# A change to a kernel

A Trainium2 kernel in raw Bass. Each change is traced through the code before it is run; then its result is given, and at the end why.

## The kernel

This version passes the check below. Parts that the changes do not touch are left out, as marked.

~~~python
from contextlib import ExitStack
import concourse.bass as bass
from concourse import mybir
F32 = mybir.dt.float32
BF16 = mybir.dt.bfloat16
I32 = mybir.dt.int32
ALU = mybir.AluOpType
ACT = mybir.ActivationFunctionType
AX_X = mybir.AxisListType.X
PE_ENGINE = mybir.EngineType.PE
P = 128
H = 32
PIECE = 125
BATCH = 25
U = 16
EPS = 1e-5
LOG_P = 7
def ceil_div(a, b):
    return -(-a // b)
def build(nc, x, src, dst, edge_attr, edge_type, W_in, b_in, W_h0, b_h0, W_h1, b_h1, W_out, b_out,
          Ws, Wa, weight, w_comp, out):
    N, D = x.shape
    E = src.shape[0]
    B, _, DO = weight.shape
    R = w_comp.shape[0]
    WINDOWS = ceil_div(N, P)
    LAST = N - (WINDOWS - 1) * P
    CHUNKS = E // P
    PAIRS = CHUNKS + WINDOWS - 1
    TRIPS = ceil_div(PAIRS, 2 * U)
    BLOCKS = ceil_div(2 * U * TRIPS, P)
    PAIR_COLS = BLOCKS * P
    PIECES = CHUNKS // PIECE
    GROUPS = ceil_div(WINDOWS, 4)
    ROW2 = DO + 1
    BANK = 512
    WB = BANK // H
    ACC_BANKS = ceil_div(WINDOWS, WB)
# ... lines 39 to 50 stand in the diff
        ctx.enter_context(nc.allow_non_contiguous_dma(reason="small tiles, node rows of 64 bytes"))
        def sb(name, shape, dt=F32):
            return ctx.enter_context(nc.sbuf_tensor(name, shape, dt))
# ... lines 54 to 69 stand in the diff
        vecs = sb("vecs", [P, 3, D])
        wcomp_t = sb("wcomp_t", [B, R])
        bases = sb("bases", [B, D, DO])
        wrel_rows = sb("wrel_rows", [R, D, DO])
        wrel = sb("wrel", [D, R * DO])
        pair_data = sb("pair_data", [P, 4, PAIR_COLS])
        idx1 = pair_data[:, 0, :].bitcast(I32)
        dst_rel = pair_data[:, 1, :]
        idx2 = pair_data[:, 2, :].bitcast(I32)
        e_edge = pair_data[:, 3, :]
        pair_w = sb("pair_w", [1, PAIR_COLS], I32)
        staged = sb("staged", [P, 2, U], I32)
        onehot = sb("onehot", [P, 2, U, P])
        rows1 = sb("rows1", [P, 2, U, H])
# ... lines 84 to 94 stand in the diff
        rnew = sb("rnew", [P, WINDOWS])
        stat = sb("stat", [P, WINDOWS])
        src_part = sb("src_part", [P, WINDOWS])
        dst_part = sb("dst_part", [P, WINDOWS])
        h_in = sb("h_in", [P, 2, D])
        h_t = sb("h_t", [D, 2, P])
        ybuf = sb("ybuf", [P, 2, R, ROW2])
        scratch = pair_data[:, :, :].rearrange("p a b -> p (a b)")
        used = [0]
        def carve(n, dt=F32):
            words = n if dt != BF16 else ceil_div(n, 2)
            v = scratch[:, used[0]:used[0] + words]
            used[0] += words
            assert used[0] <= 4 * PAIR_COLS
            return v if dt == F32 else v.bitcast(dt)
        attr = carve(2 * PIECE * D).rearrange("p (a k f) -> p a k f", a=2, k=PIECE)
        prod = carve(PIECE * D).rearrange("p (k f) -> p k f", k=PIECE)
        src_p = carve(2 * PIECE, I32).rearrange("p (a k) -> p a k", a=2)
        typ_p = carve(2 * PIECE, I32).rearrange("p (a k) -> p a k", a=2)
# ... lines 114 to 136 stand in the diff
        win_128 = sb("win_128", [P, BLOCKS])
        win_c = sb("win_c", [P, BLOCKS])
        win_t = sb("win_t", [BLOCKS, P], I32)
# ... lines 140 to 147 left out
        ps = ctx.enter_context(nc.psum_tensor("ps", [P, 8, BANK], F32))
        ps_flat = ps[:, :, :].rearrange("p b n -> p (b n)")
        acc = ps_flat[:, 0:WINDOWS * H].rearrange("p (w f) -> p w f", f=H)
        tally = ps[:, 7, 0:WINDOWS]
        s_const = sem("constants_made")
        s_iota = sem("iotas_made")
        s_w = sem("weights_loaded")
        s_bd_zero = sem("blockdiag_zeroed")
        s_bd = sem("blockdiag_loaded")
# ... lines 157 to 167 left out
        s_rec = [sem(f"records_made_{h}") for h in range(2)]
        s_rec_st = [sem(f"records_stored_{h}") for h in range(2)]
        s_hot = [sem(f"src_onehots_made_{h}") for h in range(2)]
        s_hot_used = [sem(f"src_onehots_used_{h}") for h in range(2)]
# ... lines 172 to 182 left out
        s_srt_oh = sem("sort_onehots_made")
        s_srt_ps = sem("sort_ranks_in_psum")
        s_srt_pos = sem("sort_places_ready")
# ... lines 186 to 194 stand in the diff
        s_wt = sem("pair_windows_copied")
        s_wt_st = sem("pair_windows_stored")
        s_wt_ld = sem("pair_windows_loaded")
# ... lines 198 to 204 left out
        s_feat = sem("features_ready")
        s_ft_ps = sem("features_turned")
        s_ft = sem("features_turned_copied")
        s_lin = sem("linear_in_psum")
        s_act = sem("group_of_table_made")
        s_tab = sem("node_table_stored")
        s_idx = [sem(f"indices_staged_{h}") for h in range(2)]
        s_rows = [[sem(f"rows_gathered_{l}_{h}") for h in range(2)] for l in range(5)]
        s_oh = [sem(f"dst_onehots_made_{h}") for h in range(2)]
        s_msg = [sem(f"messages_made_{h}") for h in range(2)]
        s_mm = [sem(f"rows_summed_{h}") for h in range(2)]
        s_acc = sem("sums_complete")
        s_norm = sem("first_norm_done")
        s_hin = sem("window_staged")
        s_ht_ps = sem("window_turned")
        s_ht = sem("window_turned_copied")
        s_y_ps = [[sem(f"relation_products_{k}_in_psum_{h}") for h in range(2)] for k in range(3)]
        s_ycp_a = [sem(f"relation_rows_copied_by_act_{h}") for h in range(2)]
        s_ycp_v = [sem(f"relation_rows_copied_by_dve_{h}") for h in range(2)]
        s_y_st = [sem(f"relation_rows_stored_{h}") for h in range(2)]
        s_begun = sem("gathers_begun")
        s_store = sem("stores_begun")
        s_fin = sem("result_ready")
        s_done = sem("result_stored")
        HALVES = (0, 1)
# ... lines 230 to 235 left out
        def pieces(eng, step):
            with eng.Fori(0, PIECES // 2) as i:
                for h in HALVES:
                    step(i, h, (i * 2 + h) * PIECE)
            step(PIECES // 2, 0, (PIECES - 1) * PIECE)
# ... lines 241 to 246 stand in the diff
            v_flat = weight.rearrange("b i o -> (b i o)").rearrange("(i b o) -> b i o", i=D, b=B)
            sp.dma_start(bases[:, :, :], v_flat).then_inc(s_w, 16)
            sp.dma_start(dst_all, dst_grid).then_inc(s_dst, 16)
            sp.wait_ge(s_x0, 1)
# ... lines 251 to 277 stand in the diff
            sp.wait_ge(s_wrel_sb, 1)
            sp.dma_start(wrel_dram.rearrange("(i r) o -> r i o", i=D), wrel_rows[:, :, :]).then_inc(s_wrel_st, 16)
# ... lines 280 to 318 stand in the diff
            sp.dma_start(out[0:FULL, :].rearrange("(w p) f -> p w f", p=P), x0[:, 0:WINDOWS - 1, :]
                         ).then_inc(s_done, 16)
            sp.dma_start(out[FULL:N, :], x0[0:LAST, WINDOWS - 1, :]).then_inc(s_done, 16)
            sp.wait_ge(s_done, 32)
        @block.gpsimd
        def _(pool):
            pool.iota(iota[:, :], [[1, P]], base=0, channel_multiplier=0,
                      allow_small_or_imprecise_dtypes=True).then_inc(s_iota, 1)
            pool.iota(pcol[:, :], [[0, 1]], base=0, channel_multiplier=1,
# ... lines 328 to 342 stand in the diff
                    pool.indirect_dma_start(rec_sorted, bass.IndirectOffsetOnAxis(ap=srt_pos_i[:, 0:1], axis=0),
                                            srt_rec[:, :], None).then_inc(s_srt_out, 16)
            pool.wait_ge(s_cidx, 1)
            rec_rows = rec.rearrange("(c e) f -> c (e f)", e=P)
            for b in range(BLOCKS):
                if b >= 2:
                    pool.wait_ge(s_turn, b - 1)
                pool.indirect_dma_start(gath[:, b % 2, :, :].rearrange("p e f -> p (e f)"), None, rec_rows,
                                        bass.IndirectOffsetOnAxis(ap=chunk_i[:, b:b + 1], axis=0)
                                        ).then_inc(s_gath[b % 2], 16)
            for l in range(5):
# ... lines 354 to 368 stand in the diff
                                                    bass.IndirectOffsetOnAxis(ap=staged[:, h, u:u + 1], axis=0)
                                                    ).then_inc(s_rows[l][h], 16)
        @block.vector
        def _(v):
            state = {"sem": s_dve, "base": 0, "n": 0, "sq": 0}
            def link(ins):
                state["n"] += 1
                ins.then_inc(state["sem"], 1)
                v.wait_ge(state["sem"], state["base"] + state["n"])
            def steps(i, n, c0):
                state["base"], state["n"] = i * n + c0, 0
            def after(c):
# ... lines 381 to 392 stand in the diff
            v.wait_ge(s_w, 64)
            v.tensor_copy(wa_wide[:, :, :], wide(wa_col[:, :, None], P)).then_inc(s_wide, 1)
            v.wait_ge(s_vec_ps, 1)
            v.tensor_copy(vecs[:, :, :].rearrange("p a f -> p (a f)"), ps[:, 0, 0:3 * D]).then_inc(s_vec, 1)
            v.wait_ge(s_vec, 1)
            v.wait_ge(s_wrel_ps, 1)
            v.tensor_copy(wrel_rows[:, :, :].rearrange("r i o -> r (i o)"), ps[0:R, 1, 0:D * DO]).then_inc(s_wrel_sb, 1)
            LINKS = 2
            v.wait_ge(s_dst, 48)
# ... lines 402 to 408 stand in the diff
                link(v.tensor_scalar(lo_hi[:, 1, :], src_p[:, h, :], LOG_P, None, ALU.logical_shift_right))
                v.tensor_copy(lo_b[:, 0:PIECE], lo_hi[:, 0, :])
                v.tensor_copy(hi_b[:, 0:PIECE], lo_hi[:, 1, :])
                v.tensor_reduce(rec_p[:, h, :, 3], prod, AX_X, ALU.add)
                link(v.scalar_tensor_tensor(out=rec_p[:, h, :, 0], in0=lo_hi[:, 0, :], scalar=float(WINDOWS),
                                            in1=lo_hi[:, 1, :], op0=ALU.mult, op1=ALU.add))
                v.scalar_tensor_tensor(out=rec_p[:, h, :, 2], in0=rec_p[:, h, :, 0], scalar=float(R),
                                       in1=typ_p[:, h, :], op0=ALU.mult, op1=ALU.add).then_inc(s_rec[h], 1)
# ... lines 417 to 428 stand in the diff
            link(v.tensor_scalar(win_all.bitcast(I32), dst_all, LOG_P, None, ALU.logical_shift_right))
            link(v.tensor_copy(win_f, win_all.bitcast(I32)))
            link(v.tensor_tensor(junk[:, 1:CHUNKS], win_f[:, 1:CHUNKS], win_f[:, 0:CHUNKS - 1], ALU.is_lt))
            link(v.tensor_reduce(small[:, 0:1], junk[:, 1:CHUNKS], AX_X, ALU.add))
            link(v.tensor_scalar(edge_pair[:, :], edge_pair[:, :], LOG_P, None, ALU.logical_shift_right))
            link(v.tensor_tensor(small[:, 1:2], edge_pair[:, 0:1], edge_pair[:, 1:2], ALU.is_gt))
            v.tensor_tensor(small[:, 2:3], small[:, 0:1], small[:, 1:2], ALU.add).then_inc(s_viol, 1)
            v.wait_ge(s_viol_ps, 1)
            v.tensor_scalar(small_i[:, 0:1], ps[:, 0, 0:1], 0.0, None, ALU.is_gt).then_inc(s_flag, 1)
            def rsqrt(dest, value):
                state["sq"] += 1
                value.then_inc(s_sq_in, 1)
                v.wait_ge(s_sq, state["sq"])
# ... lines 442 to 450 left out
            with v.If(unsorted):
                with v.Fori(0, WINDOWS) as w:
                    steps(w, 1, c0)
                    link(v.tensor_scalar(junk, win_f, iota[:, bass.ds(w, 1)], None, ALU.is_equal, ALU.add,
                                         accum_out=count[:, bass.ds(w, 1)]))
# ... lines 456 to 463 left out
                with v.Fori(0, CHUNKS) as k:
                    steps(k, SORT_LINKS, c1)
                    v.tensor_scalar(srt_oh[:, :], iota[:, 0:WINDOWS], win_f[:, bass.ds(k, 1)], None,
                                    ALU.is_equal).then_inc(s_srt_oh, 1)
                    v.wait_ge(s_srt_ps, k + 1)
                    link(v.tensor_tensor(srt_sum[:, :], ps[:, 0, 0:WINDOWS], carry[:, :], ALU.add))
                    link(v.tensor_tensor(srt_tmp[:, :], srt_sum[:, :], srt_oh[:, :], ALU.mult))
                    link(v.tensor_reduce(srt_pos[:, :], srt_tmp[:, :], AX_X, ALU.add))
                    link(v.tensor_tensor(carry[:, :], ps[:, 1, 0:WINDOWS], carry[:, :], ALU.add))
# ... lines 473 to 486 stand in the diff
            v.tensor_scalar(win_c[:, :], win_of[:, :], float(WINDOWS - 1), None, ALU.min).then_inc(s_winc, 1)
            v.wait_ge(s_winc, 1)
            v.wait_ge(s_wt_ps, 1)
            v.tensor_copy(win_t[:, :], ps[0:BLOCKS, 2, 0:P]).then_inc(s_wt, 1)
            def copy_turned(b):
                cols = slice(b * P, (b + 1) * P)
                v.wait_ge(s_turn, b + 1)
                v.tensor_copy(idx1[:, cols], ps[:, 3 + b % 2, 0:P])
                v.tensor_copy(dst_rel[:, cols], ps[:, 3 + b % 2, P:2 * P]).then_inc(s_out_v, 1)
            for b in range(BLOCKS):
                v.wait_ge(s_gath[b % 2], 16 * (b // 2 + 1))
                v.tensor_scalar(gath[:, b % 2, :, 1], gath[:, b % 2, :, 1], win_128[:, b:b + 1], None,
                                ALU.subtract).then_inc(s_rel, 1)
                if b:
                    copy_turned(b - 1)
# ... lines 502 to 535 stand in the diff
                for k in range(ACC_BANKS):
                    w0, w1 = k * WB, min(WINDOWS, (k + 1) * WB)
                    last = v.tensor_tensor(feat[:, w0:w1, :], acc[:, w0:w1, :],
                                           rcv[:, w0:w1, None].to_broadcast((P, w1 - w0, H)), ALU.mult)
                if l < 3:
                    last.then_inc(s_feat, 1)
                else:
                    link(last)
            z, sq = feat[:, 0:WINDOWS, 0:D], table[:, 0:WINDOWS, 0:D]
            def layer_norm(dest):
                link(v.tensor_reduce(stat[:, :], z, AX_X, ALU.add))
                link(v.tensor_scalar(stat[:, :], stat[:, :], 1.0 / D, None, ALU.mult))
                link(v.tensor_tensor(z, z, wide(stat[:, :, None], D), ALU.subtract))
                link(v.tensor_tensor(sq, z, z, ALU.mult))
                link(v.tensor_reduce(stat[:, :], sq, AX_X, ALU.add))
# ... lines 551 to 560 stand in the diff
            last.then_inc(s_norm, 1)
# ... lines 562 to 586 stand in the diff
                    v.tensor_tensor(msg[:, h, :, 0:DO], rows2[:, h, :, 0:DO], wide(coef[:, h, :, None], DO),
                                    ALU.mult).then_inc(s_msg[h], 1)
            v.wait_ge(s_acc, 5)
            for k in range(ACC_BANKS):
                w0, w1 = k * WB, min(WINDOWS, (k + 1) * WB)
                last = v.tensor_tensor(z[:, w0:w1, :], acc[:, w0:w1, DO:2 * DO],
                                       dst_part[:, w0:w1, None].to_broadcast((P, w1 - w0, DO)), ALU.mult)
            link(last)
            for k in range(ACC_BANKS):
# ... lines 596 to 605 stand in the diff
            sqrt(1)
            for b in range(BLOCKS):
                act.wait_ge(s_turn, b + 1)
                cols = slice(b * P, (b + 1) * P)
# ... lines 610 to 640 stand in the diff
            last.then_inc(s_vec_ps, 1)
            pe.matmul(ps[0:R, 1, 0:D * DO], wcomp_t[:, :], bases[:, :, :].rearrange("b i o -> b (i o)"),
# ... lines 643 to 648 left out
            def piece(i, h, col):
                per = PIECE // BATCH
                for q in range(per):
# ... lines 652 to 658 stand in the diff
            add_zero(tally, False).then_inc(s_hist, 1)
            pe.wait_ge(s_viol, 1)
            pe.matmul(ps[:, 0, 0:1], ones[:, :], small[:, 2:3], start=True, stop=True).then_inc(s_viol_ps, 1)
            pe.wait_ge(s_flag, 1)
            unsorted = pe.value_load(small_i[0:1, 0:1], min_val=0, max_val=1)
            with pe.If(unsorted):
                pe.wait_ge(s_cnt, 1)
                pe.matmul(ps[:, 0, 0:WINDOWS], ones[:, :], count[:, :], start=True, stop=True).then_inc(s_cnt_ps, 1)
                with pe.Fori(0, CHUNKS) as k:
                    pe.wait_ge(s_srt_oh, k + 1)
# ... lines 669 to 674 stand in the diff
                pe.wait_ge(s_rel, b + 1)
                if b >= 2:
                    pe.wait_ge(s_out_a, b - 1)
                    pe.wait_ge(s_out_v, b - 1)
                for f in range(4):
                    bank, col = 3 + b % 2 + 2 * (f // 2), f % 2 * P
                    last = pe.transpose(ps[:, bank, col:col + P], gath[:, b % 2, :, f], ident[:, :])
                last.then_inc(s_turn, 1)
# ... lines 683 to 695 stand in the diff
                if l == 0:
                    add_zero(tally, True)
                with pe.Fori(0, TRIPS) as i:
                    for h in HALVES:
                        pe.wait_ge(s_oh[h], i + (l * TRIPS + 1))
                        made(i, h)
                        for u in range(0, U, 4):
# ... lines 703 to 706 left out
                            for k in range(4):
# ... lines 708 to 711 left out
                                last = pe.matmul(ps_flat[:, bass.ds(windows[k] * H, H)], hot, source[:, h, u + k, :],
                                                 start=False, stop=False, skip_group_check=True)
                        last.then_inc(s_mm[h], 1)
                if l == 0:
                    add_zero(tally, False)
                for k in range(ACC_BANKS):
                    last = add_zero(ps[:, k, :], False)
                last.then_inc(s_acc, 1)
# ... lines 720 to 757 stand in the diff
          "L0_gnn_W_h1": "W_h1", "L0_gnn_b_h1": "b_h1", "L0_gnn_W_out": "W_out", "L0_gnn_b_out": "b_out",
          "L1_gnn_Ws": "Ws", "L1_gnn_Wa": "Wa", "L1_gnn_weight": "weight", "L1_gnn_w_comp": "w_comp"}
# ... lines 760 to 774 left out
~~~

## The check

Each version is built for the chip and then run in the instruction-level simulator with its race detector on. The run must end, and the outputs must be finite and agree with the reference within bounds. A version can fail by a data race, a semaphore race, a deadlock, NaN or inf, wrong values, a read of memory that it has not written, or a refusal by the build. The simulator fills memory that was never written with NaN and refuses most reads of bytes that still belong to an earlier tile. The race detector takes semaphore waits and drains, with what follows from them, as order. Queue order serves between TensorE's matmuls and transposes, except in the row-tile case below; on another engine it does not order a compute instruction's write after an earlier compute instruction's read, whatever the distance. It also counts as data races, when nothing orders them, two engines on one PSUM bank and 32-partition quadrant, reads included; two matmuls from different row tiles of one tiling mode into one bank and quadrant; and two Pool instructions in which different Q7 cores both read or both write the same 16 partitions, the cores being counted from each operand's start partition. A wait on an engine's compute instruction covers its earlier compute instructions. Most reads of SBUF or PSUM bytes last written under another tensor's name are refused, padding included.

## Change 1, to the kernel above

~~~diff
--- before.py
+++ after.py
@@ -39,12 +39,12 @@
     CQ = 25
     CP = CHUNKS // CQ
     assert E == P * CHUNKS and CHUNKS == PIECE * PIECES and PIECES % 2 == 1 and CHUNKS == CP * CQ
-    assert D == DO == 16 and ACC_BANKS <= 7 and WINDOWS <= P and R * DO == 3 * 480 and WINDOWS % 2 == 0
+    assert 2 * U * (TRIPS + 1) <= PAIR_COLS and D == DO == 16 and ACC_BANKS <= 7 and WINDOWS <= P and R * DO == 3 * 480 and WINDOWS % 2 == 0
     tab1 = nc.dram_tensor("node_table", (P * WINDOWS, H), F32).ap()
     tab2 = nc.dram_tensor("node_relation_table", (P * WINDOWS * R, ROW2), F32).ap()
     rec = nc.dram_tensor("edge_records", (E, 4), F32).ap()
     rec_sorted = nc.dram_tensor("edge_records_sorted", (E, 4), F32).ap()
-    keys_dram = nc.dram_tensor("chunk_keys", (CHUNKS,), F32).ap()
+    first_dram = nc.dram_tensor("chunk_first_dst", (CHUNKS,), F32).ap()
     pairw_dram = nc.dram_tensor("pair_windows", (BLOCKS, P), I32).ap()
     wrel_dram = nc.dram_tensor("relation_weights", (D * R, DO), F32).ap()
     with ExitStack() as ctx:
@@ -54,16 +54,16 @@
         def sem(name):
             return ctx.enter_context(nc.semaphore(name))
         iota = sb("iota", [P, P])
-        iota_b = sb("iota_b", [P, P], BF16)
+        iota_b = sb("iota_b", [P, P, BATCH], BF16)
         pcol = sb("pcol", [P, 1])
         ident = sb("ident", [P, P])
         ones = sb("ones", [P, P])
         before = sb("before", [P, P])
         zero_row = sb("zero_row", [1, BANK])
         pair_no = sb("pair_no", [P, BLOCKS])
-        chunk_no = sb("chunk_no", [P, CQ])
+        win_start = sb("win_start", [P, 1])
         blockdiag = sb("blockdiag", [P, 4, P])
-        bias = sb("bias", [P, 4, 4, H])
+        bias = sb("bias", [P, 4, H])
         ws_sb = sb("ws_sb", [DO, D])
         wa_col = sb("wa_col", [DO, 3])
         wa_wide = sb("wa_wide", [DO, 3, P])
@@ -84,11 +84,11 @@
         rows2 = sb("rows2", [P, 2, U, ROW2])
         coef = sb("coef", [P, 2, U])
         msg = sb("msg", [P, 2, U, H])
-        x0 = sb("x0", [P, WINDOWS, D])
+        x0 = sb("x0", [P, WINDOWS + 1, D])
         feat = sb("feat", [P, 4 * GROUPS, H])
         table = sb("table", [P, 4 * GROUPS, H])
-        feat_t = sb("feat_t", [P, 2, P])
-        pre = sb("pre", [P, 4, H])
+        feat_t = sb("feat_t", [P, 2, BANK])
+        pre = sb("pre", [P, 2, WB, H])
         snd = sb("snd", [P, WINDOWS])
         rcv = sb("rcv", [P, WINDOWS])
         root = sb("root", [P, WINDOWS])
@@ -114,23 +114,26 @@
         lo_hi = carve(2 * PIECE, I32).rearrange("p (a k) -> p a k", a=2)
         lo_b = carve(PIECE + 1, BF16)
         hi_b = carve(PIECE + 1, BF16)
-        oh_lo = carve(2 * BATCH * P, BF16).rearrange("p (a k n) -> p a k n", a=2, k=BATCH)
+        oh_lo = carve(2 * BATCH * P, BF16).rearrange("p (a n k) -> p a n k", a=2, k=BATCH)
         oh_hi = ybuf[:, :, :, :].rearrange("p a r f -> p (a r f)")[:, 0:BATCH * WINDOWS].bitcast(BF16).rearrange(
-            "p (a k n) -> p a k n", a=2, k=BATCH)
+            "p (a n k) -> p a n k", a=2, k=BATCH)
         rec_p = table[:, :, :].rearrange("p w f -> p (w f)")[:, 0:2 * PIECE * 4].rearrange(
             "p (a k f) -> p a k f", a=2, k=PIECE)
         one_hots = onehot[:, :, :, :].rearrange("p a u n -> p (a u n)")
         dst_all = feat[:, :, :].rearrange("p w f -> p (w f)")[:, 0:CHUNKS].bitcast(I32)
-        keys = one_hots[:, 0:CHUNKS]
+        first_all = one_hots[:, 0:CHUNKS]
         win_all = scratch[:, 0:CHUNKS]
         win_f = scratch[:, CHUNKS:2 * CHUNKS]
         junk = scratch[:, 2 * CHUNKS:3 * CHUNKS]
+        start_le = scratch[:, 2 * CHUNKS:2 * CHUNKS + BLOCKS * (WINDOWS - 1)].rearrange("p (b w) -> p b w", b=BLOCKS)
         gath = sb("gath", [P, 2, P, 4])
         edge_pair = sb("edge_pair", [P, 2], I32)
         small = sb("small", [P, 8])
         small_i = sb("small_i", [P, 2], I32)
         first = sb("first", [P, CQ])
-        first_i = sb("first_i", [P, CQ], I32)
+        starts = sb("starts", [P, 1])
+        start_diag = sb("start_diag", [P, P])
+        start_row = sb("start_row", [P, WINDOWS])
         chunk_of = sb("chunk_of", [P, BLOCKS])
         chunk_i = sb("chunk_i", [P, BLOCKS], I32)
         win_of = sb("win_of", [P, BLOCKS])
@@ -186,9 +189,11 @@
         s_srt_out = sem("sort_records_scattered")
         s_srt_cp = sem("sorted_records_copied")
         s_first = sem("first_dst_loaded")
-        s_key = sem("chunk_keys_made")
-        s_key_st = sem("chunk_keys_stored")
-        s_key_ld = sem("chunk_keys_spread")
+        s_key_st = sem("first_dst_stored")
+        s_key_ld = sem("first_dst_spread")
+        s_diag = sem("window_starts_on_diagonal")
+        s_start_ps = sem("window_starts_spread")
+        s_le = sem("window_starts_compared")
         s_cidx = sem("pair_chunks_ready")
         s_winc = sem("pair_windows_ready")
         s_wt_ps = sem("pair_windows_turned")
@@ -241,6 +246,9 @@
         block = ctx.enter_context(nc.Block())
         @block.sync
         def _(sp):
+            for h in HALVES:
+                sp.sem_inc(s_rec_st[h], 16)
+                sp.sem_inc(s_y_st[h], 16)
             sp.dma_start(ws_sb[:, :], Ws).then_inc(s_w, 16)
             sp.dma_start(wa_col[:, :], Wa.rearrange("a (k o) -> o (a k)", o=DO)).then_inc(s_w, 16)
             sp.dma_start(wcomp_t[:, :], w_comp.rearrange("r b -> b r")).then_inc(s_w, 16)
@@ -251,27 +259,26 @@
             sp.dma_start(edge_pair[0:P - 1, 0:1], dst_grid[0:P - 1, CHUNKS - 1:CHUNKS]).then_inc(s_dst, 16)
             sp.dma_start(edge_pair[0:P - 1, 1:2], dst_grid[1:P, 0:1]).then_inc(s_dst, 16)
             def piece(i, h, col):
-                sp.wait_ge(s_rec[h], i)
+                sp.wait_ge(s_rec[h], i + 1)
                 sp.dma_start(src_p[:, h, :], src_grid[:, bass.ds(col, PIECE)]).then_inc(s_piece[h], 16)
                 sp.dma_start(typ_p[:, h, :], typ_grid[:, bass.ds(col, PIECE)]).then_inc(s_piece[h], 16)
                 sp.dma_start(attr[:, h, :, :], attr_grid[:, bass.ds(col, PIECE), :]).then_inc(s_piece[h], 16)
                 if h == 0:
                     return
                 for g in HALVES:
-                    sp.wait_ge(s_rec[g], i + 1)
+                    sp.wait_ge(s_rec[g], i + 2)
                     sp.sem_inc(s_store, 1)
                     sp.dma_start(rec_grid[:, bass.ds((i * 2 + g) * PIECE, PIECE), :],
                                  rec_p[:, g, :, :]).then_inc(s_rec_st[g], 16)
             pieces(sp, piece)
-            sp.wait_ge(s_rec[0], PIECES // 2 + 1)
+            sp.wait_ge(s_rec[0], PIECES // 2 + 2)
             sp.dma_start(rec_grid[:, (PIECES - 1) * PIECE:, :], rec_p[:, 0, :, :]).then_inc(s_rec_st[0], 16)
             for l, (w, b) in enumerate(((W_in, b_in), (W_h0, b_h0), (W_h1, b_h1), (W_out, b_out))):
                 k, n = w.shape
                 for q in range(4):
                     sp.wait_ge(s_bd_zero, 1)
                     sp.dma_start(blockdiag[H * q:H * q + k, l, H * q:H * q + n], w).then_inc(s_bd, 16)
-                    sp.dma_start(bias[:, l, q, 0:n],
-                                 b.rearrange("(a n) -> a n", a=1).to_broadcast((P, n))).then_inc(s_bd, 16)
+                sp.dma_start(bias[:, l, 0:n], b.rearrange("(a n) -> a n", a=1).to_broadcast((P, n))).then_inc(s_bd, 16)
             sp.dma_start(x0[:, 0:WINDOWS - 1, :],
                          x[0:FULL, :].rearrange("(w p) f -> p w f", p=P)).then_inc(s_x, 16)
             sp.dma_start(x0[0:LAST, WINDOWS - 1, :], x[FULL:N, :]).then_inc(s_x, 16)
@@ -280,39 +287,39 @@
             sp.wait_ge(s_wrel_st, 16)
             sp.dma_start(wrel[:, :].rearrange("i (r o) -> i r o", r=R),
                          wrel_dram.rearrange("(r i) o -> i r o", i=D)).then_inc(s_wrel, 16)
-            sp.wait_ge(s_rec_st[0], 16 * (PIECES // 2 + 1))
-            sp.wait_ge(s_rec_st[1], 16 * (PIECES // 2))
+            sp.wait_ge(s_rec_st[0], 16 * (PIECES // 2 + 2))
+            sp.wait_ge(s_rec_st[1], 16 * (PIECES // 2 + 1))
             sp.wait_ge(s_flag, 1)
             unsorted = sp.value_load(small_i[0:1, 0:1], min_val=0, max_val=1)
             with sp.If(unsorted):
                 with sp.Fori(0, CHUNKS) as k:
-                    sp.wait_ge(s_srt_out, k * 16)
+                    sp.wait_ge(s_srt_out, k * 16 + 16)
                     sp.dma_start(srt_rec[:, :], rec_grid[:, bass.ds(k, 1), :].rearrange("p k f -> p (k f)")
                                  ).then_inc(s_srt_in, 16)
-                sp.wait_ge(s_srt_out, 16 * CHUNKS)
+                sp.wait_ge(s_srt_out, 16 * CHUNKS + 16)
                 sp.dma_start(rec.rearrange("(p k) f -> p (k f)", p=P),
                              rec_sorted.rearrange("(p k) f -> p (k f)", p=P)).then_inc(s_srt_cp, 16)
                 sp.wait_ge(s_srt_cp, 16)
             sp.dma_start(first[0:CP, :], rec.rearrange("(p q r) f -> p q r f", q=CQ, r=P)[:, :, 0, 1]
                          ).then_inc(s_first, 16)
-            sp.wait_ge(s_key, 1)
-            sp.dma_start(keys_dram.rearrange("(p q) -> p q", q=CQ), first[0:CP, :]).then_inc(s_key_st, 16)
+            sp.wait_ge(s_first, 16)
+            sp.dma_start(first_dram.rearrange("(p q) -> p q", q=CQ), first[0:CP, :]).then_inc(s_key_st, 16)
             sp.wait_ge(s_key_st, 16)
-            sp.dma_start(keys, keys_dram.rearrange("(a c) -> a c", a=1).to_broadcast((P, CHUNKS))
+            sp.dma_start(first_all, first_dram.rearrange("(a c) -> a c", a=1).to_broadcast((P, CHUNKS))
                          ).then_inc(s_key_ld, 16)
             sp.wait_ge(s_wt, 1)
             sp.dma_start(pairw_dram, win_t[:, :]).then_inc(s_wt_st, 16)
             sp.wait_ge(s_wt_st, 16)
             sp.dma_start(pair_w[0:1, :], pairw_dram.rearrange("(a b) p -> a (b p)", a=1)).then_inc(s_wt_ld, 16)
             for l in range(4):
-                sp.wait_ge(s_act, GROUPS * (l + 1))
+                sp.wait_ge(s_act, ACC_BANKS * (l + 1))
                 sp.dma_start(tab1.rearrange("(p w) f -> p (w f)", p=P),
                              table[:, 0:WINDOWS, :].rearrange("p w f -> p (w f)")).then_inc(s_tab, 16)
             tab2_rows = tab2.rearrange("(p w r) f -> p w (r f)", p=P, w=WINDOWS)
             with sp.Fori(0, WINDOWS // 2) as i:
                 for h in HALVES:
-                    sp.wait_ge(s_ycp_a[h], i + 1)
-                    sp.wait_ge(s_ycp_v[h], i + 1)
+                    sp.wait_ge(s_ycp_a[h], i + 2)
+                    sp.wait_ge(s_ycp_v[h], i + 2)
                     sp.dma_start(tab2_rows[:, bass.ds(i * 2 + h, 1), :],
                                  ybuf[:, h, :, :].rearrange("p r f -> p (r f)")[:, None, :]).then_inc(s_y_st[h], 16)
             sp.wait_ge(s_fin, 1)
@@ -328,15 +335,16 @@
                       allow_small_or_imprecise_dtypes=True).then_inc(s_iota, 1)
             pool.iota(pair_no[:, :], [[P, BLOCKS]], base=0, channel_multiplier=1,
                       allow_small_or_imprecise_dtypes=True).then_inc(s_iota, 1)
-            pool.iota(chunk_no[:, :], [[1, CQ]], base=0, channel_multiplier=CQ,
+            pool.iota(win_start[:, :], [[0, 1]], base=0, channel_multiplier=P,
                       allow_small_or_imprecise_dtypes=True).then_inc(s_iota, 1)
             pool.memset(blockdiag[:, :, :], 0.0).then_inc(s_iota, 1)
-            pool.memset(bias[:, :, :, :], 0.0).then_inc(s_iota, 1)
+            pool.memset(bias[:, :, :], 0.0).then_inc(s_iota, 1)
             pool.wait_ge(s_iota, 6)
             pool.memset(zero_row[:, :], 0.0).then_inc(s_bd_zero, 1)
             pool.wait_ge(s_flag, 1)
             unsorted = pool.value_load(small_i[0:1, 0:1], min_val=0, max_val=1)
             with pool.If(unsorted):
+                pool.sem_inc(s_srt_out, 16)
                 with pool.Fori(0, CHUNKS) as k:
                     pool.wait_ge(s_srt_pos, k + 1)
                     pool.sem_inc(s_begun, 1)
@@ -354,15 +362,15 @@
                 rows, tab = (rows1, tab1) if l < 4 else (rows2, tab2)
                 with pool.Fori(0, TRIPS) as i:
                     for h in HALVES:
-                        pool.wait_ge(s_idx[h], i + (l * TRIPS + 1))
+                        pool.wait_ge(s_idx[h], i + (l * (TRIPS + 1) + 1))
                         if l < 4:
-                            pool.wait_ge(s_mm[h], i + l * TRIPS)
+                            pool.wait_ge(s_mm[h], i + (l * TRIPS + 1))
                             pool.wait_ge(s_tab, 16 * (l + 1))
                         else:
-                            pool.wait_ge(s_msg[h], i)
+                            pool.wait_ge(s_msg[h], i + 1)
                             if h == 0:
-                                pool.wait_ge(s_y_st[0], 16 * (WINDOWS // 2))
-                            pool.wait_ge(s_y_st[1], 16 * (WINDOWS // 2))
+                                pool.wait_ge(s_y_st[0], 16 * (WINDOWS // 2 + 1))
+                            pool.wait_ge(s_y_st[1], 16 * (WINDOWS // 2 + 1))
                         pool.sem_inc(s_begun, 1)
                         for u in range(U):
                             pool.indirect_dma_start(rows[:, h, u, :], None, tab,
@@ -381,12 +389,16 @@
                 state["base"], state["n"] = 0, c
             def wide(a, n):
                 return a.to_broadcast((a.shape[0], a.shape[1], n))
+            for h in HALVES:
+                v.sem_inc(s_rec[h], 1)
+                v.sem_inc(s_msg[h], 1)
+                v.sem_inc(s_ycp_v[h], 1)
             v.memset(ones[:, :], 1.0)
             v.memset(x0[:, :, :], 0.0)
             v.memset(edge_pair[:, :], 0).then_inc(s_x0, 1)
             v.wait_ge(s_x0, 1)
             v.wait_ge(s_iota, 6)
-            v.tensor_copy(iota_b[:, :], iota[:, :])
+            v.tensor_copy(iota_b[:, :, :], wide(iota[:, :, None], BATCH))
             v.tensor_scalar(ident[:, :], iota[:, :], pcol[:, 0:1], None, ALU.is_equal)
             v.tensor_scalar(before[:, :], iota[:, :], pcol[:, 0:1], None, ALU.is_gt).then_inc(s_const, 1)
             v.wait_ge(s_const, 1)
@@ -402,7 +414,7 @@
             def piece(i, h, col):
                 steps(i, 2 * LINKS, h * LINKS)
                 v.wait_ge(s_piece[h], i * 48 + 48)
-                v.wait_ge(s_rec_st[h], i * 16)
+                v.wait_ge(s_rec_st[h], i * 16 + 16)
                 v.tensor_scalar(lo_hi[:, 0, :], src_p[:, h, :], P - 1, None, ALU.bitwise_and)
                 v.tensor_copy(rec_p[:, h, :, 1], dst_all[:, bass.ds(col, PIECE)])
                 v.tensor_tensor(prod, attr[:, h, :, :], vecs[:, 1:2, :].to_broadcast((P, PIECE, D)), ALU.mult)
@@ -417,12 +429,13 @@
                 per = PIECE // BATCH
                 for q in range(per):
                     g = (h * per + q) % 2
-                    v.wait_ge(s_hot_used[g], i * per + (h * per + q) // 2)
+                    v.wait_ge(s_hot_used[g], i * per + ((h * per + q) // 2 + 1))
                     cols = slice(q * BATCH, (q + 1) * BATCH)
-                    v.tensor_tensor(oh_lo[:, g, :, :], iota_b[:, None, :].to_broadcast((P, BATCH, P)),
-                                    wide(lo_b[:, cols, None], P), ALU.is_equal)
-                    v.tensor_tensor(oh_hi[:, g, :, :], iota_b[:, None, 0:WINDOWS].to_broadcast((P, BATCH, WINDOWS)),
-                                    wide(hi_b[:, cols, None], WINDOWS), ALU.is_equal).then_inc(s_hot[g], 1)
+                    v.tensor_tensor(oh_lo[:, g, :, :], iota_b[:, :, :],
+                                    lo_b[:, None, cols].to_broadcast((P, P, BATCH)), ALU.is_equal)
+                    v.tensor_tensor(oh_hi[:, g, :, :], iota_b[:, 0:WINDOWS, :],
+                                    hi_b[:, None, cols].to_broadcast((P, WINDOWS, BATCH)), ALU.is_equal
+                                    ).then_inc(s_hot[g], 1)
             pieces(v, piece)
             after(PIECES * LINKS)
             v.wait_ge(s_hist, 1)
@@ -473,14 +486,19 @@
                     v.wait_ge(s_srt_in, k * 16 + 16)
                     v.tensor_copy(srt_pos_i[:, :], srt_pos[:, :]).then_inc(s_srt_pos, 1)
             state.update(sem=s_dve_b, base=0, n=0)
-            v.wait_ge(s_first, 16)
-            link(v.tensor_copy(first_i[0:CP, :], first[0:CP, :]))
-            link(v.tensor_scalar(first_i[0:CP, :], first_i[0:CP, :], LOG_P, None, ALU.logical_shift_right))
-            v.tensor_tensor(first[0:CP, :], first_i[0:CP, :], chunk_no[0:CP, :], ALU.add).then_inc(s_key, 1)
             v.wait_ge(s_key_ld, 16)
-            for b in range(BLOCKS):
-                link(v.tensor_scalar(junk[:, 1:CHUNKS], keys[:, 1:CHUNKS], pair_no[:, b:b + 1], None,
-                                     ALU.is_le, ALU.add, accum_out=chunk_of[:, b:b + 1]))
+            link(v.tensor_scalar(junk[:, 1:CHUNKS], first_all[:, 1:CHUNKS], win_start[:, 0:1], None,
+                                 ALU.is_lt, ALU.add, accum_out=starts[:, 0:1]))
+            link(v.tensor_tensor(starts[:, :], starts[:, :], pcol[:, :], ALU.add))
+            v.tensor_scalar(start_diag[:, :], ident[:, :], starts[:, 0:1], None, ALU.mult).then_inc(s_diag, 1)
+            v.wait_ge(s_start_ps, 1)
+            link(v.tensor_copy(start_row[:, :], ps[:, 1, 0:WINDOWS]))
+            v.tensor_tensor(start_le[:, :, :], start_row[:, None, 1:WINDOWS].to_broadcast((P, BLOCKS, WINDOWS - 1)),
+                            wide(pair_no[:, :, None], WINDOWS - 1), ALU.is_le).then_inc(s_le, 1)
+            v.wait_ge(s_le, 1)
+            link(v.tensor_reduce(win_of[:, :], start_le[:, :, :], AX_X, ALU.add))
+            link(v.tensor_tensor(chunk_of[:, :], pair_no[:, :], win_of[:, :], ALU.subtract))
+            link(v.tensor_scalar(chunk_of[:, :], chunk_of[:, :], float(CHUNKS - 1), None, ALU.min))
             v.tensor_copy(chunk_i[:, :], chunk_of[:, :]).then_inc(s_cidx, 1)
             link(v.tensor_tensor(win_of[:, :], pair_no[:, :], chunk_of[:, :], ALU.subtract))
             v.tensor_scalar(win_128[:, :], win_of[:, :], float(P), None, ALU.mult)
@@ -502,34 +520,39 @@
             copy_turned(BLOCKS - 1)
             v.memset(feat[:, :, :], 0.0)
             v.wait_ge(s_x, 32)
-            v.wait_ge(s_bd, 16 * 32)
-            link(v.memset(pre[:, :, :], 0.0))
-            v.tensor_copy(feat[:, 0:WINDOWS, 0:D], x0[:, :, :]).then_inc(s_feat, 1)
-            flat = lambda t: t.rearrange("p w f -> p (w f)")
+            v.wait_ge(s_bd, 16 * 20)
+            v.tensor_copy(feat[:, 0:WINDOWS, 0:D], x0[:, 0:WINDOWS, :]).then_inc(s_feat, 1)
+            def stage(idx, i, h):
+                v.tensor_copy(staged[:, h, :], idx[:, bass.ds((i * 2 + h) * U, U)]).then_inc(s_idx[h], 1)
+            def first_indices(idx):
+                for h in HALVES:
+                    v.tensor_copy(staged[:, h, :], idx[:, h * U:(h + 1) * U]).then_inc(s_idx[h], 1)
+            def mark_dst(i, h, l):
+                v.wait_ge(s_mm[h], i + (l * TRIPS + 1))
+                v.tensor_tensor(onehot[:, h, :, :], iota[:, None, :].to_broadcast((P, U, P)),
+                                wide(dst_rel[:, bass.ds((i * 2 + h) * U, U)][:, :, None], P), ALU.is_equal
+                                ).then_inc(s_oh[h], 1)
             for l in range(4):
-                for g in range(GROUPS):
-                    n = min(4, WINDOWS - 4 * g)
-                    v.wait_ge(s_lin, l * GROUPS + g + 1)
-                    link(v.tensor_tensor(flat(pre[:, :, :]), ps[:, 2 + g % 2, 0:P], flat(bias[:, l, :, :]), ALU.add))
-                    if g == 0 and l:
+                for k in range(ACC_BANKS):
+                    w0, w1 = k * WB, min(WINDOWS, (k + 1) * WB)
+                    n = w1 - w0
+                    v.wait_ge(s_lin, l * ACC_BANKS + k + 1)
+                    link(v.tensor_tensor(pre[:, k % 2, 0:n, :], ps[:, 2 + k % 2, 0:n * H].rearrange("p (w f) -> p w f", f=H),
+                                         bias[:, l:l + 1, :].to_broadcast((P, n, H)), ALU.add))
+                    if k == 0 and l:
                         v.wait_ge(s_tab, 16 * l)
-                    scale = snd[:, 4 * g:4 * g + n, None].to_broadcast((P, n, H))
+                    scale = wide(snd[:, w0:w1, None], H)
                     if l < 3:
-                        v.scalar_tensor_tensor(out=table[:, 4 * g:4 * g + n, :], in0=pre[:, 0:n, :], scalar=0.0,
+                        v.scalar_tensor_tensor(out=table[:, w0:w1, :], in0=pre[:, k % 2, 0:n, :], scalar=0.0,
                                                in1=scale, op0=ALU.max, op1=ALU.mult).then_inc(s_act, 1)
                     else:
-                        v.tensor_tensor(table[:, 4 * g:4 * g + n, :], pre[:, 0:n, :], scale, ALU.mult
-                                        ).then_inc(s_act, 1)
-                    v.wait_ge(s_act, l * GROUPS + g + 1)
+                        v.tensor_tensor(table[:, w0:w1, :], pre[:, k % 2, 0:n, :], scale, ALU.mult).then_inc(s_act, 1)
+                first_indices(idx1)
                 with v.Fori(0, TRIPS) as i:
                     for h in HALVES:
-                        at = (i * 2 + h) * U
-                        v.wait_ge(s_rows[l][h], i * (16 * U))
-                        v.tensor_copy(staged[:, h, :], idx1[:, bass.ds(at, U)]).then_inc(s_idx[h], 1)
-                        v.wait_ge(s_mm[h], i + l * TRIPS)
-                        v.tensor_tensor(onehot[:, h, :, :], iota[:, None, :].to_broadcast((P, U, P)),
-                                        wide(dst_rel[:, bass.ds(at, U)][:, :, None], P), ALU.is_equal
-                                        ).then_inc(s_oh[h], 1)
+                        mark_dst(i, h, l)
+                        v.wait_ge(s_rows[l][h], i * (16 * U) + 16 * U)
+                        stage(idx1, i + 1, h)
                 v.wait_ge(s_acc, l + 1)
                 if l == 0:
                     rsqrt(rcv[:, :], v.tensor_scalar(stat[:, :], tally, 1.0, None, ALU.max))
@@ -551,10 +574,10 @@
                 rsqrt(stat[:, :], v.tensor_scalar(stat[:, :], stat[:, :], 1.0 / D, EPS, ALU.mult, ALU.add))
                 return v.tensor_tensor(dest, z, wide(stat[:, :, None], D), ALU.mult)
             v.wait_ge(s_tab, 16 * 4)
-            link(v.tensor_tensor(z, z, x0[:, :, :], ALU.add))
-            link(layer_norm(x0[:, :, :]))
+            link(v.tensor_tensor(z, z, x0[:, 0:WINDOWS, :], ALU.add))
+            link(layer_norm(x0[:, 0:WINDOWS, :]))
             for k, part in ((0, src_part), (2, dst_part)):
-                link(v.tensor_tensor(sq, x0[:, :, :], vecs[:, k:k + 1, :].to_broadcast((P, WINDOWS, D)), ALU.mult))
+                link(v.tensor_tensor(sq, x0[:, 0:WINDOWS, :], vecs[:, k:k + 1, :].to_broadcast((P, WINDOWS, D)), ALU.mult))
                 last = v.tensor_reduce(part[:, :], sq, AX_X, ALU.add)
                 if k == 0:
                     link(last)
@@ -562,25 +585,21 @@
             third = R // 3
             with v.Fori(0, WINDOWS // 2) as i:
                 for h in HALVES:
-                    v.wait_ge(s_y_st[h], i * 16)
+                    v.wait_ge(s_y_st[h], i * 16 + 16)
                     v.tensor_copy(ybuf[:, h, :, DO:ROW2],
                                   src_part[:, bass.ds(i * 2 + h, 1)][:, :, None].to_broadcast((P, R, 1)))
                     for k in (1, 2):
-                        v.wait_ge(s_y_ps[k][h], i + 1)
+                        v.wait_ge(s_y_ps[k][h], i + k)
                         last = v.tensor_copy(ybuf[:, h, k * third:(k + 1) * third, 0:DO],
                                              ps[:, 2 + 3 * h + k, 0:480].rearrange("p (r o) -> p r o", o=DO))
                     last.then_inc(s_ycp_v[h], 1)
+            first_indices(idx2)
             with v.Fori(0, TRIPS) as i:
                 for h in HALVES:
-                    at = (i * 2 + h) * U
-                    v.wait_ge(s_rows[4][h], i * (16 * U))
-                    v.tensor_copy(staged[:, h, :], idx2[:, bass.ds(at, U)]).then_inc(s_idx[h], 1)
-                    v.wait_ge(s_mm[h], i + 4 * TRIPS)
-                    v.tensor_tensor(onehot[:, h, :, :], iota[:, None, :].to_broadcast((P, U, P)),
-                                    wide(dst_rel[:, bass.ds(at, U)][:, :, None], P), ALU.is_equal
-                                    ).then_inc(s_oh[h], 1)
+                    mark_dst(i, h, 4)
                     v.wait_ge(s_rows[4][h], i * (16 * U) + 16 * U)
-                    v.tensor_tensor(coef[:, h, :], rows2[:, h, :, DO], e_edge[:, bass.ds(at, U)], ALU.add
+                    stage(idx2, i + 1, h)
+                    v.tensor_tensor(coef[:, h, :], rows2[:, h, :, DO], e_edge[:, bass.ds((i * 2 + h) * U, U)], ALU.add
                                     ).then_inc(s_coef, 1)
                     v.tensor_copy(msg[:, h, :, DO:2 * DO], rows2[:, h, :, 0:DO])
                     v.wait_ge(s_coef, i * 2 + h + 1)
@@ -596,10 +615,12 @@
                 w0, w1 = k * WB, min(WINDOWS, (k + 1) * WB)
                 last = v.tensor_tensor(z[:, w0:w1, :], acc[:, w0:w1, 0:DO], z[:, w0:w1, :], ALU.add)
             link(last)
-            link(v.tensor_tensor(z, z, x0[:, :, :], ALU.add))
-            layer_norm(x0[:, :, :]).then_inc(s_fin, 1)
+            link(v.tensor_tensor(z, z, x0[:, 0:WINDOWS, :], ALU.add))
+            layer_norm(x0[:, 0:WINDOWS, :]).then_inc(s_fin, 1)
         @block.scalar
         def _(act):
+            for h in HALVES:
+                act.sem_inc(s_ycp_a[h], 1)
             def sqrt(n):
                 act.wait_ge(s_sq_in, n)
                 act.activation(root[:, :], stat[:, :], ACT.Sqrt).then_inc(s_sq, 1)
@@ -610,31 +631,38 @@
                 act.copy(idx2[:, cols], ps[:, 5 + b % 2, 0:P])
                 act.copy(e_edge[:, cols], ps[:, 5 + b % 2, P:2 * P]).then_inc(s_out_a, 1)
             for l in range(4):
-                for g in range(GROUPS):
-                    act.wait_ge(s_ft_ps, l * GROUPS + g + 1)
-                    if g >= 2:
-                        act.wait_ge(s_lin, l * GROUPS + g - 1)
-                    act.copy(feat_t[:, g % 2, :], ps[:, g % 2, 0:P]).then_inc(s_ft, 1)
+                for k in range(ACC_BANKS):
+                    n = min(4, GROUPS - 4 * k) * P
+                    act.wait_ge(s_ft_ps, l * ACC_BANKS + k + 1)
+                    if k >= 2:
+                        act.wait_ge(s_lin, l * ACC_BANKS + k - 1)
+                    act.copy(feat_t[:, k % 2, 0:n], ps[:, k % 2, 0:n]).then_inc(s_ft, 1)
                 if l == 0:
                     sqrt(2)
             sqrt(3)
             third = R // 3
+            def stage_window(n, h):
+                act.copy(h_in[:, h, :], x0[:, bass.ds(n, 1), :].rearrange("p w f -> p (w f)")).then_inc(s_hin, 1)
             act.wait_ge(s_norm, 1)
+            act.copy(h_in[:, 0, :], x0[:, 0, :]).then_inc(s_hin, 1)
             with act.Fori(0, WINDOWS // 2) as i:
                 for h in HALVES:
                     n = i * 2 + h
-                    act.wait_ge(s_ht_ps, n)
-                    act.copy(h_in[:, h, :], x0[:, bass.ds(n, 1), :].rearrange("p w f -> p (w f)")).then_inc(s_hin, 1)
                     act.wait_ge(s_ht_ps, n + 1)
-                    act.wait_ge(s_y_ps[2][h], i)
+                    act.wait_ge(s_y_ps[2][h], i + 1)
                     act.copy(h_t[:, h, :], ps[0:D, h, 0:P]).then_inc(s_ht, 1)
-                    act.wait_ge(s_y_st[h], i * 16)
+                    stage_window(n + 1, 1 - h)
+                    act.wait_ge(s_y_st[h], i * 16 + 16)
                     act.wait_ge(s_y_ps[0][h], i + 1)
                     act.copy(ybuf[:, h, 0:third, 0:DO], ps[:, 2 + 3 * h, 0:480].rearrange("p (r o) -> p r o", o=DO)
                              ).then_inc(s_ycp_a[h], 1)
             sqrt(4)
         @block.tensor
         def _(pe):
+            for h in HALVES:
+                pe.sem_inc(s_hot_used[h], 1)
+                pe.sem_inc(s_mm[h], 1)
+                pe.sem_inc(s_y_ps[2][h], 1)
             pe.wait_ge(s_wide, 1)
             for k in range(3):
                 last = pe.matmul(ps[:, 0, k * D:(k + 1) * D], wa_wide[:, k, :], ws_sb[:, :], start=True, stop=True)
@@ -652,7 +680,7 @@
                     g = (h * per + q) % 2
                     pe.wait_ge(s_hot[g], i * per + (h * per + q) // 2 + 1)
                     for k in range(BATCH):
-                        last = pe.matmul(tally, oh_lo[:, g, k, :], oh_hi[:, g, k, :], start=False, stop=False,
+                        last = pe.matmul(tally, oh_lo[:, g, :, k], oh_hi[:, g, :, k], start=False, stop=False,
                                          skip_group_check=True)
                     last.then_inc(s_hot_used[g], 1)
             pieces(pe, piece)
@@ -669,6 +697,9 @@
                     pe.matmul(ps[:, 0, 0:WINDOWS], before[:, :], srt_oh[:, :], start=True, stop=True)
                     pe.matmul(ps[:, 1, 0:WINDOWS], ones[:, :], srt_oh[:, :], start=True, stop=True
                               ).then_inc(s_srt_ps, 1)
+            pe.wait_ge(s_diag, 1)
+            pe.matmul(ps[:, 1, 0:WINDOWS], ones[:, :], start_diag[:, 0:WINDOWS], start=True, stop=True
+                      ).then_inc(s_start_ps, 1)
             pe.wait_ge(s_winc, 1)
             pe.transpose(ps[0:BLOCKS, 2, 0:P], win_c[:, :], ident[:, :]).then_inc(s_wt_ps, 1)
             for b in range(BLOCKS):
@@ -683,13 +714,16 @@
             pe.wait_ge(s_out_a, BLOCKS)
             pe.wait_ge(s_out_v, BLOCKS)
             pe.wait_ge(s_wt_ld, 16)
-            def linear(l, g):
-                n = l * GROUPS + g
+            def linear(l, k):
+                n = l * ACC_BANKS + k
                 pe.wait_ge(s_ft, n + 1)
-                if g >= 2:
+                if k >= 2:
                     pe.wait_ge(s_act, n - 1)
-                pe.matmul(ps[:, 2 + g % 2, 0:P], feat_t[:, g % 2, :], blockdiag[:, l, :],
-                          start=True, stop=True).then_inc(s_lin, 1)
+                for q in range(min(4, GROUPS - 4 * k)):
+                    cols = slice(q * P, (q + 1) * P)
+                    last = pe.matmul(ps[:, 2 + k % 2, cols], feat_t[:, k % 2, cols], blockdiag[:, l, :],
+                                     start=True, stop=True)
+                last.then_inc(s_lin, 1)
             def sum_rows(l, source, made):
                 for k in range(ACC_BANKS):
                     add_zero(ps[:, k, :], True)
@@ -720,38 +754,46 @@
             for l in range(4):
                 pe.wait_ge(s_feat, l + 1)
                 if l == 0:
-                    pe.wait_ge(s_bd, 16 * 32)
-                for g in range(GROUPS):
-                    n = l * GROUPS + g
-                    if g >= 2:
-                        pe.wait_ge(s_ft, n - 1)
-                    pe.transpose(ps[:, g % 2, 0:P], feat[:, 4 * g:4 * g + 4, :].rearrange("p w f -> p (w f)"),
-                                 ident[:, :]).then_inc(s_ft_ps, 1)
-                    if g:
-                        linear(l, g - 1)
-                linear(l, GROUPS - 1)
-                pe.wait_ge(s_act, GROUPS * (l + 1))
+                    pe.wait_ge(s_bd, 16 * 20)
+                for k in range(ACC_BANKS):
+                    if k >= 2:
+                        pe.wait_ge(s_ft, l * ACC_BANKS + k - 1)
+                    for q in range(min(4, GROUPS - 4 * k)):
+                        w = 16 * k + 4 * q
+                        last = pe.transpose(ps[:, k % 2, q * P:(q + 1) * P],
+                                            feat[:, w:w + 4, :].rearrange("p w f -> p (w f)"), ident[:, :])
+                    last.then_inc(s_ft_ps, 1)
+                    if k:
+                        linear(l, k - 1)
+                linear(l, ACC_BANKS - 1)
+                pe.wait_ge(s_act, ACC_BANKS * (l + 1))
                 def landed(i, h, l=l):
                     pe.wait_ge(s_rows[l][h], i * (16 * U) + 16 * U)
                 sum_rows(l, rows1, landed)
             pe.wait_ge(s_norm, 1)
             pe.wait_ge(s_wrel, 16)
+            pe.wait_ge(s_hin, 1)
+            pe.transpose(ps[0:D, 0, 0:P], h_in[:, 0, :], ident[:, :]).then_inc(s_ht_ps, 1)
             with pe.Fori(0, WINDOWS // 2) as i:
                 for h in HALVES:
                     n = i * 2 + h
-                    pe.wait_ge(s_hin, n + 1)
-                    pe.transpose(ps[0:D, h, 0:P], h_in[:, h, :], ident[:, :]).then_inc(s_ht_ps, 1)
+                    def product(k):
+                        last = pe.matmul(ps[:, 2 + 3 * h + k, 0:480], h_t[:, h, :], wrel[:, k * 480:(k + 1) * 480],
+                                         start=True, stop=True)
+                        last.then_inc(s_y_ps[k][h], 1)
                     pe.wait_ge(s_ht, n + 1)
-                    pe.wait_ge(s_ycp_a[h], i)
-                    pe.wait_ge(s_ycp_v[h], i)
-                    for k in range(3):
-                        pe.matmul(ps[:, 2 + 3 * h + k, 0:480], h_t[:, h, :], wrel[:, k * 480:(k + 1) * 480],
-                                  start=True, stop=True).then_inc(s_y_ps[k][h], 1)
+                    pe.wait_ge(s_ycp_a[h], i + 1)
+                    pe.wait_ge(s_ycp_v[h], i + 1)
+                    product(0)
+                    pe.wait_ge(s_hin, n + 2)
+                    pe.transpose(ps[0:D, 1 - h, 0:P], h_in[:, 1 - h, :], ident[:, :]).then_inc(s_ht_ps, 1)
+                    product(1)
+                    product(2)
             for h in HALVES:
-                pe.wait_ge(s_ycp_a[h], WINDOWS // 2)
-                pe.wait_ge(s_ycp_v[h], WINDOWS // 2)
+                pe.wait_ge(s_ycp_a[h], WINDOWS // 2 + 1)
+                pe.wait_ge(s_ycp_v[h], WINDOWS // 2 + 1)
             def ready(i, h):
-                pe.wait_ge(s_msg[h], i + 1)
+                pe.wait_ge(s_msg[h], i + 2)
             sum_rows(4, msg, ready)
 _NAMES = {"src": "src", "dst": "dst", "x": "x", "edge_attr_16": "edge_attr", "edge_type_90": "edge_type",
           "L0_gnn_W_in": "W_in", "L0_gnn_b_in": "b_in", "L0_gnn_W_h0": "W_h0", "L0_gnn_b_h0": "b_h0",
~~~

### Trace

1. Hunks in order.
 - Assert `2*U*(TRIPS+1) <= PAIR_COLS`; `keys_dram` becomes `first_dram`.
 - `iota_b` grows to [P,P,25], `win_start` replaces `chunk_no`, and `bias` loses its q axis.
 - `x0` gains a window; `feat_t` and `pre` are bank-sized.
 - One-hot layout becomes (a n k).
 - New `start_le`, `starts`, `start_diag`, `start_row`, `s_diag`, `s_start_ps`, `s_le`.
 - Opening `sem_inc`s on `s_rec_st`, `s_y_st`, `s_rec`, `s_msg`, `s_ycp_v`, `s_ycp_a`, `s_hot_used`, `s_mm`, `s_y_ps[2]`, `s_srt_out`, with waits raised.
 - Pair windows come from window starts through PSUM bank 1.
 - Linear layers go by bank (`ACC_BANKS`), not by group.
 - Indices are staged one trip ahead.
 - The window loop stages and turns window n+1 early.

2. Sizes. N and E are not printed. `carve` needs 4000+2000+250+250+250+63+63+3200 = 10076 words, so PAIR_COLS >= 2519. `first[0:CP]` needs CHUNKS <= 3200, and CHUNKS is an odd multiple of 125. `dst_all` in `feat` needs CHUNKS <= 128*GROUPS. A fitting case is CHUNKS 3125, WINDOWS 98: PAIRS 3222, TRIPS 101, BLOCKS 26, PAIR_COLS 3328. The assert needs 32*102 = 3264 <= 3328 and holds. With CHUNKS 3125 and even WINDOWS from 98 to 112, TRIPS is 101 or 102, never a multiple of 4. Other draws cannot be settled from the page. The visible tensors come to about 180 KB per partition, against roughly 208 KiB usable by the Trainium skill's SBUF page; growth is about 14 KB.

3. Opening increments: can a wait be short or over-fed?
 - `s_rec[h]`: 1 first; sp loads at i+1 and stores at i+2, so trip 0's store still needs one real record.
 - `s_rec_st`: 16 from sp, before sp's own DMAs; DVE waits i*16+16, so trip 1 needs one full store. End totals 16*(PIECES//2+2) and +1 match.
 - `s_hot_used[g]`: five per trip per g; waits i*5+(0..4)+1 fit one extra.
 - `s_srt_out`: the increment sits in Pool's own `If`, ahead of its scatters; sp waits k*16+16 and 16*CHUNKS+16.
 Each increment stands on the queue that later issues the real increments, so no other increment can stand in for it.

4. One-hots. `oh_lo` is 128x25 per half, written from `iota_b[:, :, :]` and `lo_b[:, None, cols]`. The matmul takes `oh_lo[:, g, :, k]`, 128 columns at step 25, and `oh_hi[:, g, :, k]`, WINDOWS columns. Stationary and moving operands agree on k, and partitions stay in dim 0. `iota_b` is written before the `s_const` increment, and that wait covers it.

5. Window starts. Is the new formula the same as the old? Old: chunk c begins at pair c + (first[c]>>7). New: window w begins at pair w + count of c>=1 with first[c] < 128w. The two sets of steps interleave as complements, so p - win gives the old chunk. `first` holds dst as a float (`rec_p[...,1]` is a copy), so `is_lt` with `win_start` is exact. Padding p gives chunk CHUNKS after the min: CHUNKS-1, and `win_of` is recomputed from it, as before.
 That sentence misstates the clip: the min yields CHUNKS-1 directly. Then `win_of` >= WINDOWS, `win_128` exceeds every dst and `dst_rel` is negative, so padding rows match nothing.

6. Their ordering. `starts` is linked, then `start_diag` increments `s_diag`; PE writes bank 1 after it, and DVE reads after `s_start_ps`. Earlier bank 1 reads by DVE precede `s_diag`. `ident` times a finite start gives no NaN. `start_le` spans words 6250..8772, over `junk`, whose write is linked; ACT's `idx2` begins at word 6656 but is written only after `s_cidx`, the gathers, `s_rel` and `s_turn`. `s_le` precedes the reduce. The removed `s_first` wait on DVE is implied by `s_key_ld`.

7. Linear by bank. Bank k has up to four transposes into `ps[:, k%2]` and four matmuls into `ps[:, 2+k%2]`; nothing accumulates, so clearing bits is harmless (the PSUM page: bits, not data). For k=6: one group, n=2, 64 columns read of 128 written. PE waits `s_ft` >= l*7+k-1 before reusing a transpose bank, ACT waits `s_lin` l*7+k-1 before reusing `feat_t`, and PE waits `s_act` n-1 before rewriting a linear bank. Bias loads: 4*(4+1)=20, matching 16*20.
 The wait on `s_act` after each table write is gone. Is `pre[k%2]` rewritten while op k-2 still reads it? The link on `pre` at k-1 waits on a DVE instruction issued after that read, which covers it. Across layers, PE's wait on all of `s_act` comes before `s_lin`. The `pre` memset is not needed, since only 0:n is read.

8. Staging. Layer l: `first_indices` adds one, then TRIPS more, so Pool's l*(TRIPS+1)+1+i is right: layer 1 trip 0 needs 103 with TRIPS 101. `stage(i+1)` overwrites `staged[h]` after `s_rows[l][h]` reaches 256(i+1), so all sixteen gathers that read it are done. Could trip i+1's gathers help an earlier `s_rows` wait? They start only after that full count was seen. Rows are protected: Pool waits `s_mm` i+l*TRIPS+1. At the last trip columns 3232..3264 are read; `copy_turned` wrote all 3328, and the value is unused. The next `first_indices` follows `s_acc` and links.

9. Layer 5 (index 4). `mark_dst` at i=0 needs `s_mm` 4*TRIPS+1, which is the exact total. Pool trip 1 needs `s_msg` 2, after the DVE reads of `rows2`; PE waits i+2. `coef` and `msg` reuse is covered by `s_mm`, which follows `s_msg`. `first_all` inside `onehot` was last read under links.

10. Window loop. n=0: ACT stages window 0 (`s_hin` 1), PE turns it (`s_ht_ps` 1). ACT copies `h_t[0]` under `s_y_ps[2][0]` >= 1 (opening), stages window 1; PE does product 0, waits `s_hin` 2, turns into bank 1, then products 1 and 2. ACT does not block between `s_ht` and `s_hin`, so no cycle closes.
 Middle n: bank 1-h was read by ACT at n-1, covered by `s_ht` n+1. `h_in[1-h]` was read by the transpose of n-1, covered by `s_ht_ps` n+1. DVE waits i+1 and i+2 for k=1,2, fitting the one opening increment on k=2.
 Last n=97: window 98 of `x0` is the memset zeros, `s_hin` reaches 99, and bank 0 gets an unread turn. Final waits WINDOWS//2+1 match one opening plus 49.

11. Weighing. No certain fault was found. The riskiest new accesses are the unguarded reuse of `pre`, closed by the `link` on `pre` at k-1, and the overshoot of `stage(idx, i+1, h)`, closed by the new assert. Remaining doubt lies in unprinted shapes and lines. The forecast is a pass.

Verdict before the run: it passes the check (chance of passing: 87 in 100).

### Result

The version failed with a data race.

~~~text
RaceCondition: Single-core race (core 0)
WRITE(feat) without proper synchronization with prior op WRITE(feat) which is DVE instruction #590, but this WRITE is only synchronized with DVE instructions through #585.
Prior Instruction I-1386 : DVE Memset out=[dt.float32@feat_set:[[3200, 128], [1, 3200]]] mode=Const constant=0 
Current Instruction I-1389 : DVE TensorCopy wait:S[blockdiag_loaded]>=320 out=[dt.float32@feat_set:[[3200, 128], [32, 98], [1, 16]]] in=[dt.float32@x0_set:[[1584, 128], [1, 1568]]]  update:S[features_ready]++1
~~~

## Trying a fix

The message names two DVE writes of `feat`: Memset #590 over all 3200 words per partition, then the TensorCopy of 98 windows by 16 columns. The copy is known to follow DVE work only through #585, so the memset may still be writing over its bytes. Between them stand `v.wait_ge(s_x, 32)` and `v.wait_ge(s_bd, 16 * 20)`, both waits on DMAs; neither counts the memset, and DVE queue order is not enough. Before the change, `link(v.memset(pre[:, :, :], 0.0))` stood after it, and its wait also covered the earlier memset. Step 7 dropped that line because only `pre` values were considered. The repair must supply a DVE completion wait between the two writes. Linking the `feat` memset itself does this without restoring the unneeded `pre` memset. The printed reuses of `pre`, `table` and `staged` keep other waits.

~~~diff
--- before.py
+++ after.py
@@ -519,5 +519,5 @@
                     copy_turned(b - 1)
             copy_turned(BLOCKS - 1)
-            v.memset(feat[:, :, :], 0.0)
+            link(v.memset(feat[:, :, :], 0.0))
             v.wait_ge(s_x, 32)
             v.wait_ge(s_bd, 16 * 20)
~~~

The link increments `s_dve_b` on the memset and waits for that count before the copy, so both `feat` writes are ordered. The helper advances `state["n"]`, so later links count correctly; none of the printed ones after it stands in a `Fori`. It waits only on DVE's own memset, so no cycle arises. The main risk is a second fault in the new layer loops, staging or window pipeline, which the run had not reached; the printed waits there appear complete. Chance of passing: 87 in 100.

The patched version passed the check.

The pass confirms that the missing completion wait on the `feat` memset was the fault and that no second fault hid behind it in the check; the patched version was not run on a chip. The link cures it and gives up no part of the change. One wording is off: "Step 7 dropped that line". The change's diff deleted it, and step 7 only approved the deletion. "The repair must supply a DVE completion wait" is too strict: the check also takes a drain between the two writes as order.

## Why change 1 failed

The deciding rule is in the check's text: it takes semaphore waits and drains, with what follows from them, as order, and lets queue order serve between TensorE's matmuls and transposes, except for two matmuls from different row tiles of one tiling mode into one bank and quadrant. The message shows that on DVE it does not order a write after an earlier write. A wait on an engine's compute instruction covers its earlier compute instructions, which is how the deleted link protected the `feat` writes before the change. Harm on a chip is unclear: the Trainium skill's Vector engine page measures stale same-engine reads after writes, a different case from two overlapping writes.

The trace in hindsight. Step 7 went wrong: "The `pre` memset is not needed, since only 0:n is read." That holds for the values, and the patched version passes without that memset; the mistake is to treat the deleted line as a plain fill, although a wait went with it. Step 1 did not list the removal, and no step visited the pair of `feat` writes. The body of `link`, with its `v.wait_ge(state["sem"], ...)`, and the unlinked `v.memset(feat[:, :, :], 0.0)` are printed, so the missing order could be read off before the run.

Step 11's "No certain fault was found" falls with it, and so does "Remaining doubt lies in unprinted shapes and lines", since the deciding lines are printed. Step 2's trial WINDOWS of 98 agrees with the message. Its growth of about 14 KB leaves out what `bias` and the dropped tensors give back: the net is about 12 KB per partition, and the result does not turn on it. The patched version passed, so the run bears out the deciding order in steps 8 and 10.

To carry over. When an edit removes an instruction that carries a completion wait, list the earlier accesses that the wait covered and check that each later conflicting access to those bytes is still ordered after them, by a wait, a drain or what follows from these, or by queue order where it counts, even if the removed result is unused.
